# A change to a kernel

A Trainium2 kernel in raw Bass. Each change is traced through the code before it is run; then its result is given, and at the end why.

## The inputs

From the reference program:

~~~python
kernel_name = 'mk_decoder_postln_d2_seqx_r8_2e2f58'
~~~

The reference program's inputs, by name, type and shape:

~~~text
x: float32 [16, 128, 128]
ctx_1024: float32 [16, 120, 128]
mask_Bx1xSxS2_ik1: int32 [16, 1, 128, 120]
L0_attn_W_in: float32 [128, 512]
L0_attn_conv_w: float32 [256, 4]
L0_attn_conv_b: float32 [256]
L0_attn_W_x: float32 [256, 32]
L0_attn_W_dt: float32 [16, 256]
L0_attn_b_dt: float32 [256]
L0_attn_A_log: float32 [256, 16]
L0_attn_D: float32 [256]
L0_attn_W_out: float32 [256, 128]
L0_xattn_Wq: float32 [128, 128]
L0_xattn_bq: float32 [128]
L0_xattn_Wk: float32 [128, 128]
L0_xattn_bk: float32 [128]
L0_xattn_Wv: float32 [128, 128]
L0_xattn_bv: float32 [128]
L0_xattn_Wo: float32 [128, 128]
L0_xattn_bo: float32 [128]
L0_ffn_phi_w: float32 [2048, 128]
L0_ffn_phi_b: float32 [2048]
L0_ffn_expert_w: float32 [64, 128, 128]
L0_ffn_expert_b: float32 [64, 128]
L1_attn_past_kv: float32 [16, 8, 8]
L1_attn_W_qkv: float32 [128, 384]
L1_attn_gn_weight: float32 [16]
L1_attn_gn_bias: float32 [16]
L1_xattn_Wq: float32 [128, 128]
L1_xattn_bq: float32 [128]
L1_xattn_Wk: float32 [128, 128]
L1_xattn_bk: float32 [128]
L1_xattn_Wv: float32 [128, 128]
L1_xattn_bv: float32 [128]
L1_xattn_Wo: float32 [128, 128]
L1_xattn_bo: float32 [128]
L1_ffn_W_fc: float32 [512, 128]
L1_ffn_b_fc: float32 [512]
L1_ffn_A_fc: float32 [16, 128]
L1_ffn_B_fc: float32 [512, 16]
L1_ffn_W_proj: float32 [128, 512]
L1_ffn_b_proj: float32 [128]
L1_ffn_A_proj: float32 [16, 512]
L1_ffn_B_proj: float32 [128, 16]
~~~

## The kernel

This version passes the check below. Parts that the changes do not touch are left out, as marked.

~~~python
from contextlib import ExitStack
import numpy as np
import concourse.bass as bass
from concourse import mybir
from concourse.bass import ds
F32 = mybir.dt.float32
BF16 = mybir.dt.bfloat16
I32 = mybir.dt.int32
ALU = mybir.AluOpType
ACT = mybir.ActivationFunctionType
AX = mybir.AxisListType
NT, P, D = 16, 128, 128
# ... lines 13 to 18 left out
NE, PS = 64, 32
E = NE * PS
EC_N = E // P
FF, R = 512, 16
FC = FF // P
LN_EPS = 1e-5
# ... lines 25 to 29 left out
def build(nc, a, out):
    ctx = ExitStack()
    with ctx:
        def sb(name, shape, dt=F32):
            return ctx.enter_context(nc.sbuf_tensor(name, shape, dt))
        def sem(name):
            return ctx.enter_context(nc.semaphore(name))
        bank = ctx.enter_context(nc.psum_tensor("bank", [P, 8, 512], F32))
        arena = sb("arena", [P, NT * E])
        X = sb("X", [P, NT, D])
        slots = sb("slots", [P, 2, E])
# ... lines 41 to 47 stand in the diff
        mean_w = sb("mean_w", [P, P])
        hmask = sb("hmask", [P, NH])
        selcol = sb("selcol", [P, NS])
        mhalf = sb("mhalf", [P, 16])
        xs = sb("xs", [P, 2, D])
        xr = sb("xr", [P, 2, D])
        xT = sb("xT", [P, 2, 256])
        lny = sb("lny", [P, 2, GT, D])
        lnst = sb("lnst", [P, 2, GT, 6])
        lnmv = sb("lnmv", [P, 2, GT, 2])
        lnve = sb("lnve", [P, 2, GT])
        lnrs = sb("lnrs", [P, 2, GT])
        wa = sb("wa", [P, 2, 4, D])
        ab = sb("ab", [P, 2, 3])
# ... lines 62 to 72 stand in the diff
            off[0] += cols
            assert off[0] <= NT * E
            return v if dt == F32 else v.bitcast(dt)
        xconv = carve(NC * NT * P).rearrange("p (c n) -> p c n", c=NC)
        sz = carve(NC * NT * P).rearrange("p (c n) -> p c n", c=NC)
        dt_all = carve(NC * NT * P).rearrange("p (c n) -> p c n", c=NC)
        dtx_all = carve(NC * NT * P).rearrange("p (c n) -> p c n", c=NC)
        dA = carve(2 * 4 * GW).rearrange("p (b n) -> p b n", b=2)
        dBx = carve(2 * 4 * GW).rearrange("p (b n) -> p b n", b=2)
        Bs = carve(NT * P // 2, BF16)
# ... lines 83 to 117 left out
        on = carve(2 * D).rearrange("p (b n) -> p b n", b=2)
        oT = carve(2 * D).rearrange("p (b n) -> p b n", b=2)
        wraw = carve(4 * D).rearrange("p (i n) -> p i n", i=4)
        top_attn = off[0]
        EC = arena[:, :].rearrange("p (t e) -> p t e", t=NT)
        xtl = slotsT[:, 0, :, :]
# ... lines 124 to 132 stand in the diff
        rd = carve(2 * NH * P).rearrange("p (b h n) -> p b h n", b=2, h=NH)
        qkT = carve(2 * 2 * D).rearrange("p (b n) -> p b n", b=2)
        vpad = carve(2 * NH * 32).rearrange("p (b h n) -> p b h n", b=2, h=NH)
# ... lines 136 to 166 left out
        hT = carve(2 * FC * GW).rearrange("p (b c n) -> p b c n", b=2, c=FC)
        ld_const, ld_x, ld_mamba, ld_attn, ld_moe = (sem(f"ld_{n}") for n in ("const", "x", "mamba", "attn", "moe"))
        ld_eb, ld_ret, ld_xa1, ld_ffn = (sem(f"ld_{n}") for n in ("eb", "ret", "xa1", "ffn"))
# ... lines 170 to 176 stand in the diff
        m_tr, m_xT, m_mm, m_silu, m_silz = (sem(f"m_{n}") for n in ("tr", "xT", "mm", "silu", "silz"))
        m_wx, m_dtin, m_bs, m_dtp, m_abs, m_ln1, m_relu, m_dt, m_dtx = (sem(f"m_{n}") for n in ("wx", "dtin", "bs", "dtp", "abs", "ln", "relu", "dt", "dtx"))
        m_dA, m_dz, m_B, m_dBx, m_h, m_sum, m_y, m_o, m_A = (sem(f"m_{n}") for n in ("dA", "dz", "B", "dBx", "h", "sum", "y", "o", "A"))
        m_e, m_split = sem("m_e"), sem("m_split")
        a_xs, a_xr, a_tr, a_xT, a_qkv, a_qk, a_v, a_kexp, a_mb, a_esc = (sem(f"a_{n}") for n in ("xs", "xr", "tr", "xT", "qkv", "qk", "v", "kexp", "mb", "esc"))
# ... lines 182 to 189 stand in the diff
        f_w, f_wp, f_wt, f_wc, f_xs, f_tr, f_xT, f_h, f_g, f_o = (sem(f"f_{n}") for n in ("w", "wp", "wt", "wc", "xs", "tr", "xT", "h", "g", "o"))
        passed_dve, passed_act, passed_pool = sem("passed_dve"), sem("passed_act"), sem("passed_pool")
        block = ctx.enter_context(nc.Block())
        def tile(buf, t, k=1):
            v = buf[:, ds(t, k), :]
            return v.rearrange("p a n -> p (a n)") if k == 1 else v
# ... lines 196 to 206 left out
        def steps(eng, step):
# ... lines 208 to 212 left out
            for t in range(NT - 4, NT + 1):
                step(t // 2, t % 2)
        def ok(t):
            return not isinstance(t, int) or 0 <= t < NT
        def bc(ap, n):
            return ap.to_broadcast([ap.shape[0], ap.shape[1], n])
        def mid(ap, n):
            return ap.unsqueeze(1).to_broadcast([ap.shape[0], n, ap.shape[1]])
        def num(x):
            return isinstance(x, int)
        @block.sync
# ... lines 224 to 229 stand in the diff
            sp.dma_start(w_in, a["L0_attn_W_in"]).then_inc(ld_mamba, 16)
            sp.dma_start(cwb.rearrange("p d k -> p (d k)"),
                         a["L0_attn_conv_w"].rearrange("d k -> (d k)").partition_broadcast(P)).then_inc(ld_mamba, 16)
            for dst, name in ((convb, "L0_attn_conv_b"), (bdt, "L0_attn_b_dt"), (Dv, "L0_attn_D")):
                sp.dma_start(dst, a[name].rearrange("(c p) -> p c", p=P), allow_slow_non_contiguous=True).then_inc(ld_mamba, 16)
# ... lines 235 to 242 left out
            sp.dma_start(X[:, :, :], xt).then_inc(ld_x, 16)
            for g in range(2, G):
                sp.wait_ge(m_tr, g - 1)
                sp.dma_start(xs4[:, g % 2, :, :], xt[:, GT * g:GT * g + GT, :]).then_inc(ld_xs4[g % 2], 16)
            for i, n in enumerate(("Wq", "Wk", "Wv", "Wo")):
                sp.dma_start(wa[:, 0, i, :], a["L0_xattn_" + n]).then_inc(ld_attn, 16)
            for lay in range(2):
                for i, n in enumerate(("bq", "bk", "bv")):
                    sp.dma_start(ab[:, lay, i:i + 1], a[f"L{lay}_xattn_{n}"].rearrange("(p o) -> p o", o=1)).then_inc(ld_attn, 16)
                sp.dma_start(abr[:, lay, :], a[f"L{lay}_xattn_bo"].partition_broadcast(P)).then_inc(ld_attn, 16)
# ... lines 253 to 256 left out
            for row in (0, 64, 96):
                sp.dma_start(slots[row:row + 1, 0, :], pb_row).then_inc(ld_moe, 16)
            def attn_loads(lay):
                def step(j, par):
                    t, u = 2 * j + par, NT * lay + 2 * j + par
# ... lines 262 to 264 left out
                    if lay == 0:
                        if not (num(t) and t < 2):
                            sp.wait_ge(a_mb, t - 1)
# ... lines 268 to 282 stand in the diff
            sp.dma_start(kvl, a["L1_attn_past_kv"].rearrange("h d e -> (h d) e")).then_inc(ld_ret, 16)
            sp.dma_start(gnw, a["L1_attn_gn_weight"].partition_broadcast(P)).then_inc(ld_ret, 16)
            sp.dma_start(gnb, a["L1_attn_gn_bias"].partition_broadcast(P)).then_inc(ld_ret, 16)
# ... lines 286 to 288 left out
            sp.dma_start(bpr, a["L1_ffn_b_proj"].partition_broadcast(P)).then_inc(ld_ffn, 16)
# ... lines 290 to 298 left out
            for g in range(G):
                sp.wait_ge(x_ready, LN_FFN + g + 1)
                sp.dma_start(ot[:, GT * g:GT * g + GT, :], X[:, GT * g:GT * g + GT, :]).then_inc(stored, 16)
            sp.wait_ge(stored, 16 * OUT_DMAS)
        @block.gpsimd
        def _(pool):
            def ln_rstd(e, par, k):
                pool.wait_ge(lnmv_s, e + 1)
                pool.sem_inc(passed_pool, 1)
                pool.tensor_scalar(lnve[:, par, 0:k], lnmv[:, par, 0:k, 1], LN_EPS, None, ALU.add).then_inc(lnve_s, 1)
                pool.wait_ge(lnve_s, e + 1)
                pool.tensor_tensor(lnrs[:, par, 0:k], lnve[:, par, 0:k], mhalf[:, 0:k], ALU.pow).then_inc(lnrs_s, 1)
            pool.memset(mhalf[:, :], -0.5)
            pool.memset(mean_w[:, :], 1.0 / P)
            pool.memset(onesb[:, :], 1.0).then_inc(set_p, 1)
# ... lines 314 to 326 left out
            def attention(lay, ln0):
                def stage(t, par):
                    u = NT * lay + t
                    if not (num(u) and u < 2):
                        pool.wait_ge(a_tr, u - 1)
                    pool.tensor_copy(xs[:, par, :], tile(X, t)).then_inc(a_xs, 1)
# ... lines 333 to 335 left out
                def step(j, par):
                    t = 2 * j + par
                    u = NT * lay + t
                    if ok(t + 3):
                        stage(t + 3, 1 - par)
                    if ok(t):
                        if not (num(t) and t < 2):
                            pool.wait_ge(lny_s, ln0 + t - 1)
                        pool.tensor_tensor(xr[:, par, :], tile(X, t), abr[:, lay, :], ALU.add).then_inc(a_xr, 1)
                    if ok(t + 2):
                        pool.wait_ge(a_qk, u + 3)
                        if not (num(u) and u < 0):
                            pool.wait_ge(a_s, 2 * u + 2)
                        pool.tensor_tensor(kexp[:, par, :, :], mid(kT[:, par, :], NH), bc(hmask[:, :].unsqueeze(2), SK),
                                           ALU.mult).then_inc(a_kexp, 1)
# ... lines 351 to 397 stand in the diff
            pool.wait_ge(x_ready, LN_RET)
            pool.wait_ge(ld_ret, 16 * 5)
            def stage(t, par):
                if not (num(t) and t < 2):
                    pool.wait_ge(r_tr, t - 1)
                pool.tensor_copy(xs[:, par, :], tile(X, t)).then_inc(r_xs, 1)
            stage(0, 0)
            def step(j, par):
                t = 2 * j + par
                if ok(t + 3):
                    stage(t + 3, 1 - par)
                if ok(t):
                    if not (num(t) and t < 2):
                        pool.wait_ge(lny_s, LN_RET + t - 1)
                    pool.tensor_tensor(xr[:, par, :].rearrange("p (h e) -> p h e", e=HD), tile(X, t).rearrange("p (h e) -> p h e", e=HD),
                                       bc(gnb.unsqueeze(2), HD), ALU.add).then_inc(r_xr, 1)
                if ok(t + 2):
# ... lines 415 to 417 left out
                    pool.tensor_tensor(qexp[:, par, :, :], mid(qkT[:, par, 0:P], NH), bc(hmask[:, :].unsqueeze(2), P),
                                       ALU.mult).then_inc(r_qe, 1)
                if ok(t - 1):
                    pool.wait_ge(r_ve, t)
                    pool.tensor_tensor(gsc[:, 1 - par, 3:4], gsc[:, 1 - par, 2:3], mhalf[:, 0:1], ALU.pow).then_inc(r_rs, 1)
# ... lines 423 to 440 left out
        def _(act):
            A = act.activation
# ... lines 443 to 490 left out
            def attention(lay, ln0):
# ... lines 492 to 505 left out
                def step(j, par):
                    t = 2 * j + par
                    u = NT * lay + t
                    if ok(t + 2):
# ... lines 510 to 512 left out
                        act.copy(xT[:, par, 0:P + SK], bank[:, 1, 0:P + SK]).then_inc(a_xT, 1)
                    if ok(t + 1):
                        probs(u + 1, 1 - par, 0)
                    if ok(t - 1):
# ... lines 517 to 519 left out
                        act.copy(oT[:, 1 - par, :], bank[:, 1, 0:D]).then_inc(a_otc, 1)
                    if ok(t + 2):
# ... lines 522 to 526 left out
                        A(kT[:, par, :], bank[:, 0, P:P + SK], ACT.Identity, bias=ab[:, lay, 1:2]).then_inc(a_qk, 1)
# ... lines 528 to 532 left out
                    if ok(t):
# ... lines 534 to 538 left out
                        act.copy(poT[:, par, :, :], bank[:, 6, :].rearrange("p (r n) -> p r n", r=4)).then_inc(a_po, 1)
                steps(act, step)
            act.wait_ge(ld_attn, 16 * 12)
            attention(0, LN_XA0)
# ... lines 543 to 576 stand in the diff
                    for b in range(2):
                        act.wait_ge(c_tr, 4 * (t + 1) + b + 1)
                        if b == 0 and not (num(t) and t < 1):
                            act.wait_ge(c_y, t)
                        act.copy(slotsT[:, 1 - par, 4 * b:4 * b + 4, :], bank[:, b, :].rearrange("p (c n) -> p c n", c=4)).then_inc(c_ca, 1)
            steps(act, step)
            act.wait_ge(x_ready, LN_RET)
            def step(j, par):
                t = 2 * j + par
                if ok(t + 2):
# ... lines 587 to 589 left out
                    act.copy(xT[:, par, 0:P], bank[:, 1, 0:P]).then_inc(r_xT, 1)
# ... lines 591 to 595 left out
                    act.copy(qkT[:, par, :], bank[:, 0, 0:2 * P]).then_inc(r_qk, 1)
                if ok(t + 1):
# ... lines 598 to 600 left out
                    act.copy(crs[:, 1 - par, :], bank[:, 0, 3 * P:4 * P]).then_inc(r_crc, 1)
                if ok(t):
# ... lines 603 to 605 left out
                    act.copy(rpo[:, par, :, :], bank[:, 6, :].rearrange("p (r n) -> p r n", r=4)).then_inc(r_po, 1)
            steps(act, step)
            act.wait_ge(set_w, 7)
            act.copy(wa[:, 1, :, :], bank[:, 0, :].rearrange("p (i n) -> p i n", i=4)).then_inc(set_w, 1)
# ... lines 610 to 614 left out
            act.copy(bT[0:R, FF:FF + D], bank[0:R, 1, 0:D]).then_inc(f_wc, 1)
            act.wait_ge(f_wt, 3)
            act.copy(w1T, bank[:, 2, :]).then_inc(f_wc, 1)
            act.wait_ge(f_wt, 4)
            act.copy(w2T, bank[:, 3, :].rearrange("p (c n) -> p c n", c=FC)).then_inc(f_wc, 1)
            def step(j, par):
# ... lines 621 to 624 left out
                act.copy(fxT[:, par, :], bank[:, 0, :]).then_inc(f_xT, 1)
                for c in range(FC):
# ... lines 627 to 629 left out
                    A(hT[:, par, c, :], bank[:, 2 + c, :], ACT.Gelu, bias=bfcr[:, c:c + 1]).then_inc(f_g, 1)
            pairs(act, G, step)
        @block.vector
        def _(dve):
            TT, TS, STT, RED = dve.tensor_tensor, dve.tensor_scalar, dve.scalar_tensor_tensor, dve.tensor_reduce
            def ln_stats(e, par, acc, res, k):
                y = lny[:, par, 0:k, :] if k > 1 else lny[:, par, 0, :]
                TT(y, acc, res, ALU.add).then_inc(lny_s, 1)
                dve.wait_ge(lny_s, e + 1)
                for i in range(k):
                    ins = dve.bn_stats(lnst[:, par, i, :], lny[:, par, i, :])
                ins.then_inc(lnst_s, 1)
                dve.wait_ge(lnst_s, e + 1)
                dve.sem_inc(passed_dve, 1)
                for i in range(k):
                    ins = dve.bn_aggr(lnmv[:, par, i, :], lnst[:, par, i, :])
                ins.then_inc(lnmv_s, 1)
            def ln_norm(e, par, t, k):
                dve.wait_ge(lnrs_s, e + 1)
                for i in range(k):
                    ins = TS(tile(X, t + i), lny[:, par, i, :], lnmv[:, par, i, 0:1], lnrs[:, par, i:i + 1], ALU.subtract, ALU.mult)
# ... lines 651 to 657 stand in the diff
            for k in range(KC):
                ins = TT(wk[:, k, :], w_in[:, 0:DI], cwb[:, :, k], ALU.mult)
            ins.then_inc(set_v, 1)
            dve.wait_ge(m_A, 1)
            TS(Am, Am, -1.0, None, ALU.mult).then_inc(m_A, 1)
            for g in range(G):
                gw = slice(GW * g, GW * g + GW)
# ... lines 665 to 668 left out
                TT(bres, bank[:, 7, :], Bs[:, gw], ALU.subtract).then_inc(m_split, 1)
# ... lines 670 to 672 left out
                TT(Bs[96:128, gw], bres[96:128, :], Bs[96:128, gw], ALU.subtract).then_inc(m_bs, 1)
# ... lines 674 to 679 left out
                TT(dt_all[:, :, gw], sp_r, sp_l, ALU.add).then_inc(m_dt, 1)
                dve.wait_ge(m_dt, g + 1)
                TT(dtx_all[:, :, gw], dt_all[:, :, gw], xconv[:, :, gw], ALU.mult).then_inc(m_dtx, 1)
            dve.wait_ge(m_dtx, G)
            def quad(g, k):
# ... lines 685 to 688 left out
                TT(dBx[:, k % 2, :].rearrange("p (s n) -> p s n", s=4), bank[:, 0:4, :],
                   mid(dtx_all[:, c, ds(GW * g, GW)], 4), ALU.mult).then_inc(m_dBx, 1)
                dve.wait_ge(m_dz, kk + 1)
                dve.wait_ge(m_dBx, kk + 1)
                dve.tensor_tensor_scan(dBx[:, k % 2, :], dA[:, k % 2, :], dBx[:, k % 2, :], 0.0, ALU.mult, ALU.add).then_inc(m_h, 1)
# ... lines 694 to 714 left out
            def attention(lay, ln0):
# ... lines 716 to 740 left out
                def step(j, par):
# ... lines 742 to 745 left out
                    if ok(t - 1):
# ... lines 747 to 752 left out
                        TT(on[:, 1 - par, :].rearrange("p (h n) -> p h n", h=NH), o[:, :, 0:HD], bc(rden[:, 1 - par, :, :], HD), ALU.mult).then_inc(a_on, 1)
# ... lines 754 to 771 left out
            dve.memset(slots[:, 0, :], 0.0).then_inc(set_w, 1)
            attention(0, LN_XA0)
            dve.wait_ge(ld_moe, 64)
            dve.tensor_copy(phib[:, :], slots[:, 0, :]).then_inc(e_pb, 1)
            dve.wait_ge(e_pb, 1)
            TT(slots[:, 1, :], slots[:, 0, :], phib[:, :], ALU.subtract).then_inc(e_pb, 1)
            dve.wait_ge(e_pb, 2)
            dve.tensor_copy(phib[64:128, :], slots[64:128, 1, :]).then_inc(e_pb, 1)
            dve.wait_ge(e_pb, 3)
            TT(phib[96:128, :], slots[96:128, 1, :], phib[96:128, :], ALU.subtract).then_inc(e_pb, 1)
# ... lines 782 to 829 stand in the diff
                    for b in range(2, 4):
                        dve.wait_ge(c_tr, 4 * (t + 1) + b + 1)
                        if b == 2 and not (num(t) and t < 1):
# ... lines 833 to 836 left out
                if ok(t):
                    dve.wait_ge(c_y, t + 1)
                    ln_stats(LN_MOE + t, par, bank[:, 4 + par, 0:D], tile(X, t), 1)
            steps(dve, step)
            dve.wait_ge(ld_ret, 16 * 5)
            STT(kvbd.rearrange("p (h e) -> p h e", e=HD), mid(kvl, NH), float(NH * HD), bc(hmask[:, :].unsqueeze(2), HD), ALU.mult, ALU.mult).then_inc(set_v, 1)
            dve.memset(vpad[:, :, :, HD:32], 0.0)
            def decayed(t, par, hf):
# ... lines 845 to 847 left out
                TT(rd[:, par, 8 * hf:8 * hf + 8, :].rearrange("p (b h) n -> p b (h n)", b=2), bank[:, 2 + 2 * hf:4 + 2 * hf, :],
                   decay[:, 8 * hf:8 * hf + 8, :].rearrange("p (b h) n -> p b (h n)", b=2), ALU.mult).then_inc(r_rd, 1)
            def step(j, par):
# ... lines 851 to 854 left out
                if ok(t - 1):
                    dve.wait_ge(r_sel, t)
                    dve.wait_ge(r_crc, t)
                    TT(gr[:, q, :], bank[:, 7, 0:D], crs[:, q, :], ALU.add).then_inc(r_r, 1)
                    dve.wait_ge(r_r, t)
                    dve.bn_stats(gst[:, q, :], gr[:, q, :]).then_inc(r_st, 1)
                    dve.wait_ge(r_st, t)
                    dve.sem_inc(passed_dve, 1)
                    dve.bn_aggr(gmv[:, q, :], gst[:, q, :]).then_inc(r_mv, 1)
# ... lines 864 to 895 left out
            RED(amx[:, 1:2], wf2, AX.X, ALU.max, apply_absolute_value=True).then_inc(f_w, 1)
            dve.wait_ge(f_w, 2)
            TS(amx[:, 4:6], amx[:, 2:4], 1.0 / QMAX, None, ALU.mult).then_inc(f_wp, 1)
# ... lines 899 to 902 left out
            for i, (w, tq) in enumerate(((wf1.rearrange("p c n -> p (c n)"), tq1), (wf2, tq2))):
                TS(tq, w, amx[:, 6 + i:7 + i], ROUND, ALU.mult, ALU.add).then_inc(f_wp, 1)
                dve.wait_ge(f_wp, n + 1)
                TS(tq, tq, ROUND, QMAX, ALU.subtract, ALU.min).then_inc(f_wp, 1)
                dve.wait_ge(f_wp, n + 2)
                TS(tq, tq, -QMAX - 1.0, amx[:, 4 + i:5 + i], ALU.max, ALU.mult).then_inc(f_wp, 1)
                dve.wait_ge(f_wp, n + 3)
                TT(tq, tq, w, ALU.subtract).then_inc(f_wp, 1)
                dve.wait_ge(f_wp, n + 4)
                TT(w, w, tq, ALU.add).then_inc(f_wp, 1)
                n += 5
            TS(afc[0:R, :], afc[0:R, :], 2.0, None, ALU.mult)
            TS(apj[0:R, :], apj[0:R, :], 2.0, None, ALU.mult).then_inc(f_wp, 1)
# ... lines 916 to 923 left out
            ln_norm(LN_FFN + G - 1, 1, GT * (G - 1), GT)
        @block.tensor
# ... lines 926 to 932 stand in the diff
                pe.wait_ge(ld_xs4[par], 16 * (g // 2 + 1))
                if g >= 1:
                    pe.wait_ge(m_xT, g)
                for j in range(GT):
                    ins = pe.transpose(bank[:, 0, P * j:P * j + P], xs4[:, par, j, :], I)
# ... lines 938 to 945 left out
                for c in range(NC):
                    if g >= 1:
                        pe.wait_ge(m_silz, 2 * (g - 1) + c + 1)
                    MM(bank[:, 3 + c, :], w_in[:, DI + P * c:DI + P * c + P], xTp[:, par, :, KC - 1:], start=True, stop=True).then_inc(m_mm, 1)
            for g in range(G):
# ... lines 951 to 960 left out
                for c in range(NC):
                    MM(bank[:, 5 + c, :], wdt[0:R, P * c:P * c + P], dtin[0:R, :], start=True, stop=True).then_inc(m_dtp, 1)
# ... lines 963 to 999 left out
            def attention(lay, ln0):
# ... lines 1001 to 1015 left out
                def step(j, par):
# ... lines 1017 to 1047 left out
                    if ok(t - 1):
                        pe.wait_ge(a_otc, u)
                        MM(bank[:, 1, 0:D], oT[:, 1 - par, :], wo, start=True, stop=True).then_inc(a_out, 1)
# ... lines 1051 to 1075 left out
            for b in range(4):
                for i in range(4):
                    ins = pe.transpose(bank[:, b, P * i:P * i + P], phir[:, 4 * b + i, :], I)
                ins.then_inc(set_w, 1)
            pe.wait_ge(e_phi, 4)
            pe.wait_ge(e_pb, 4)
            def step(j, par):
                t = 2 * j + par
# ... lines 1084 to 1118 stand in the diff
                    pe.wait_ge(c_n, t + 2)
                    for b in range(4):
                        if not (num(t) and t < 0):
                            if b < 2:
                                pe.wait_ge(c_ca, 2 * t + b + 1)
# ... lines 1124 to 1130 stand in the diff
                        pe.wait_ge(lny_s, LN_MOE + t - 1)
                    pe.wait_ge(c_ca, 2 * t + 2)
                    pe.wait_ge(c_cv, 2 * t + 2)
                    for c in range(EC_N):
                        ins = MM(bank[:, 4 + par, 0:D], slotsT[:, par, c, :], Yt[:, c, :], start=(c == 0), stop=(c == EC_N - 1))
# ... lines 1136 to 1148 left out
            def step(j, par):
                t = 2 * j + par
                if ok(t + 2):
# ... lines 1152 to 1154 left out
                    pe.transpose(bank[:, 1, 0:P], xs[:, par, :], I).then_inc(r_tr, 1)
# ... lines 1156 to 1216 left out
            def up(g, par):
# ... lines 1218 to 1224 left out
                for c in range(FC):
                    if not (num(g) and g == 0):
                        pe.wait_ge(f_g, 4 * (g - 1) + c + 1)
                    MM(bank[:, 2 + c, :], w1T[:, P * c:P * c + P], fxT[:, par, :], start=True, stop=True).then_inc(f_h, 1)
# ... lines 1229 to 1243 left out
def shape_constants():
    p = np.arange(P)
    gamma = 1.0 - 2.0 ** (-5.0 - np.arange(NH, dtype=np.float64))
    diff = p[None, :] - p[:, None]
    decay = np.where(diff[:, None, :] >= 0, gamma[None, :, None] ** np.maximum(diff, 0)[:, None, :], 0.0)
    part = p[:, None]
    return {
        "c_ident": np.eye(P, dtype=np.float32),
        "c_hmask": (part // HD == np.arange(NH)[None, :]).astype(np.float32),
# ... lines 1253 to 1258 stand in the diff
    import numpy as _np
    import concourse.bacc as _bacc
    from concourse import mybir as _mybir
# ... lines 1262 to 1268 left out
    out = nc.dram_tensor("out_0", (NT, P, D), F32, kind="ExternalOutput").ap()
# ... lines 1270 to 1272 left out
~~~

## The check

Each version is built for the chip and then run in the instruction-level simulator with its race detector on. The run must end, and the outputs must be finite and agree with the reference within bounds. A version can fail by a data race, a semaphore race, a deadlock, NaN or inf, wrong values, a read of memory that it has not written, or a refusal by the build. The simulator fills memory that was never written with NaN and refuses most reads of bytes that still belong to an earlier tile. The race detector takes semaphore waits and drains, with what follows from them, as order. Queue order serves between TensorE's matmuls and transposes, except in the row-tile case below; on another engine it does not order a compute instruction's write after an earlier compute instruction's read, whatever the distance. It also counts as data races, when nothing orders them, two engines on one PSUM bank and 32-partition quadrant, reads included; two matmuls from different row tiles of one tiling mode into one bank and quadrant; and two Pool instructions in which different Q7 cores both read or both write the same 16 partitions, the cores being counted from each operand's start partition. A wait on an engine's compute instruction covers its earlier compute instructions. Most reads of SBUF or PSUM bytes last written under another tensor's name are refused, padding included.

## Change 1, to the kernel above

~~~diff
--- before.py
+++ after.py
@@ -41,7 +41,7 @@
         slotsT = sb("slotsT", [P, 2, EC_N, P])
         phiT = sb("phiT", [P, E])
         phib = sb("phib", [P, E], BF16)
-        Yt = sb("Yt", [P, EC_N, D])
+        spare = sb("spare", [P, E])
         ident = sb("ident", [P, P])
         identb = sb("identb", [P, P], BF16)
         onesb = sb("onesb", [P, P], BF16)
@@ -62,11 +62,12 @@
         abr = sb("abr", [P, 2, D])
         sel9 = sb("sel9", [P, 4 * (HD + 1)])
         sel8 = sb("sel8", [P, 4 * HD])
+        sel4 = sb("sel4", [P, P])
         rC = sb("rC", [P, NT, PS])
         mxn = sb("mxn", [P, 2, NE])
         mxp = sb("mxp", [P, 2, PS])
         rD = sb("rD", [P, 2, NE])
-        sm = sb("sm", [P, 96])
+        sm = sb("sm", [P, 96 + 4])
         off = [0]
         def carve(cols, dt=F32):
             v = arena[:, off[0]:off[0] + cols]
@@ -124,9 +125,15 @@
         xtlT = slotsT[:, 1, :, :]
         phir = slotsT[:, 0, :, :]
         lgc = slotsT[:, :, :, :].rearrange("p b c n -> p b (c n)")
-        fold = Yt[:, 0:12, :].rearrange("p c n -> p (c n)")
-        moe_y = slots[:, 0, :].rearrange("p (c n) -> p c n", c=EC_N)
-        ew = slots[:, 1, :].rearrange("p (b e n) -> p b e n", b=4, e=4)
+        fold = spare[:, 0:E // 2]
+        Yt = phiT[:, :].rearrange("p (c n) -> p c n", c=EC_N)
+        ring = [b.rearrange("p (k e n) -> p k e n", k=4, e=4) for b in (slots[:, 0, :], slots[:, 1, :], spare[:, :])]
+        RING = 4 * len(ring)
+        bve, bnm, brs, bof = (sm[:, 32 + EC_N * i:32 + EC_N * (i + 1)] for i in range(4))
+        def in_place(t):
+            return isinstance(t, int) and t < 3
+        def ew(c):
+            return ring[c % RING // 4][:, c % 4, :, :]
         off[0] = 0
         decay = carve(NH * P).rearrange("p (h n) -> p h n", h=NH)
         qexp = carve(2 * NH * P).rearrange("p (b h n) -> p b h n", b=2, h=NH)
@@ -170,7 +177,7 @@
         ld_xs4 = [sem("ld_xs4_0"), sem("ld_xs4_1")]
         ld_ctx = [sem("ld_ctx0"), sem("ld_ctx1")]
         ld_mask = [sem("ld_mask0"), sem("ld_mask1")]
-        ld_ew = [sem(f"ld_ew{i}") for i in range(4)]
+        ld_ew = [sem(f"ld_ew{i}") for i in range(3)]
         stored = sem("stored")
         set_v, set_p, set_w = sem("set_v"), sem("set_p"), sem("set_w")
         lny_s, lnst_s, lnmv_s, lnve_s, lnrs_s, x_ready = (sem(n) for n in ("ln_y", "ln_stats", "ln_mv", "ln_ve", "ln_rstd", "x_ready"))
@@ -182,8 +189,8 @@
         a_s, a_max, a_sub, a_exp, a_pt, a_ptc, a_pv, a_po, a_sel = (sem(f"a_{n}") for n in ("s", "max", "sub", "exp", "pt", "ptc", "pv", "po", "sel"))
         a_rden, a_on, a_ot, a_otc, a_out, a_flag, a_bvo, a_bias = (sem(f"a_{n}") for n in ("rden", "on", "ot", "otc", "out", "flag", "bvo", "bias"))
         e_xs, e_tr, e_xT, e_log, e_lgc, e_mxp, e_mxn, e_subD, e_subC, e_expD, e_expC = (sem(f"e_{n}") for n in ("xs", "tr", "xT", "log", "lgc", "mxp", "mxn", "subD", "subC", "expD", "expC"))
-        e_sum, e_sumC, e_rD, e_rC, e_Dn, e_xt, e_pb, e_phi, e_fold1, e_fold2 = (sem(f"e_{n}") for n in ("sum", "sumC", "rD", "rC", "Dn", "xt", "pb", "phi", "fold1", "fold2"))
-        y_clip, y_mv, y_ve, y_n, y_tanh, y_tr, y_trc, y_mm, y_out = (sem(f"y_{n}") for n in ("clip", "mv", "ve", "n", "tanh", "tr", "trc", "mm", "out"))
+        e_sum, e_sumC, e_rD, e_rC, e_Dn, e_xt, e_pb, e_phi, e_fold, e_sum32 = (sem(f"e_{n}") for n in ("sum", "sumC", "rD", "rC", "Dn", "xt", "pb", "phi", "fold", "sum32"))
+        y_xt, y_clip, y_mv, y_ve, y_tanh, y_tr, y_trc, y_mm, y_out = (sem(f"y_{n}") for n in ("xt", "clip", "mv", "ve", "tanh", "tr", "trc", "mm", "out"))
         c_n, c_tr, c_ca, c_cv, c_y = (sem(f"c_{n}") for n in ("n", "tr", "ca", "cv", "y"))
         r_xs, r_xr, r_tr, r_xT, r_qkv, r_cr, r_qk, r_crc, r_v, r_qe, r_s, r_rd, r_pv, r_po, r_sel = (sem(f"r_{n}") for n in ("xs", "xr", "tr", "xT", "qkv", "cr", "qk", "crc", "v", "qe", "s", "rd", "pv", "po", "sel"))
         r_r, r_st, r_mv, r_m1, r_d, r_v2, r_m2, r_ve, r_rs, r_t1, r_t2 = (sem(f"r_{n}") for n in ("r", "st", "mv", "m1", "d", "v2", "m2", "ve", "rs", "t1", "t2"))
@@ -224,6 +231,7 @@
         def _(sp):
             for dst, name in ((ident, "c_ident"), (hmask, "c_hmask"), (selcol, "c_selcol"), (sel9, "c_sel9"), (sel8, "c_sel8")):
                 sp.dma_start(dst[:, :], a[name]).then_inc(ld_const, 16)
+            sp.dma_start(sel4[0:4, :], a["c_sel4"]).then_inc(ld_const, 16)
             xt = a["x"].rearrange("t p d -> p t d")
             sp.dma_start(xs4[:, 0, :, :], xt[:, 0:GT, :]).then_inc(ld_xs4[0], 16)
             sp.dma_start(xs4[:, 1, :, :], xt[:, GT:2 * GT, :]).then_inc(ld_xs4[1], 16)
@@ -268,15 +276,14 @@
                         sp.dma_start(maskb[:, par, :], tile(a["mask_Bx1xSxS2_ik1"].rearrange("t o q k -> q t (o k)"), t)).then_inc(ld_mask[par], 16)
                 pairs(sp, NT, step)
             attn_loads(0)
-            sp.wait_ge(e_xt, NT)
-            ebv = a["L0_ffn_expert_b"].rearrange("(c n) h -> n c h", n=4)
-            for n in range(4):
-                sp.dma_start(moe_y[32 * n:32 * n + 32, :, :], ebv[n].partition_broadcast(PS)).then_inc(ld_eb, 16)
+            sp.wait_ge(e_log, 4 * NT)
+            sp.dma_start(phiT[0:4, :].rearrange("p (c h) -> p c h", c=EC_N), a["L0_ffn_expert_b"].rearrange("(c n) h -> n c h", n=4)).then_inc(ld_eb, 16)
+            sp.wait_ge(y_xt, 4)
             ewv = a["L0_ffn_expert_w"].rearrange("(c n) d h -> c d n h", n=4)
             for c in range(EC_N):
-                if c >= 4:
-                    sp.wait_ge(y_mm, c - 3)
-                sp.dma_start(ew[:, c % 4, :, :], ewv[c]).then_inc(ld_ew[c % 4], 16)
+                if c >= RING:
+                    sp.wait_ge(y_mm, c - RING + 1)
+                sp.dma_start(ew(c), ewv[c]).then_inc(ld_ew[c % 3], 16)
             sp.wait_ge(x_ready, LN_RET)
             sp.dma_start(decay, a["c_decay"]).then_inc(ld_ret, 16)
             sp.dma_start(wqkv, a["L1_attn_W_qkv"]).then_inc(ld_ret, 16)
@@ -351,47 +358,47 @@
                     if ok(t - 1):
                         ln_rstd(ln0 + t - 1, 1 - par, 1)
                 steps(pool, step)
-            pool.wait_ge(ld_const, 80)
+            pool.wait_ge(ld_const, 96)
             attention(0, LN_XA0)
             pool.wait_ge(x_ready, LN_MOE)
-            def moe_stage(t, par):
-                if not (num(t) and t < 2):
-                    pool.wait_ge(e_tr, t - 1)
-                pool.tensor_copy(xs[:, par, :], tile(X, t)).then_inc(e_xs, 1)
-            moe_stage(0, 0)
             def step(j, par):
                 t = 2 * j + par
-                if ok(t + 3):
-                    moe_stage(t + 3, 1 - par)
+                if ok(t + 1):
+                    pool.wait_ge(e_mxp, t + 2)
+                    pool.tensor_tensor(tile(EC, t + 1).rearrange("p (n s) -> p n s", s=PS), lgc[:, 1 - par, :].rearrange("p (n s) -> p n s", s=PS),
+                                       mid(mxp[:, 1 - par, :], NE), ALU.subtract).then_inc(e_subC, 1)
                 if ok(t):
-                    pool.wait_ge(e_expC, t + 1)
-                    if not (num(t) and t == 0):
-                        pool.wait_ge(e_sumC, t)
-                    c = tile(EC, t)
-                    pool.tensor_tensor(fold[:, 0:E // 2], c[:, 0:E // 2], c[:, E // 2:E], ALU.add).then_inc(e_fold1, 1)
-                    pool.wait_ge(e_fold1, t + 1)
-                    pool.tensor_tensor(fold[:, E // 2:3 * E // 4], fold[:, 0:E // 4], fold[:, E // 4:E // 2], ALU.add).then_inc(e_fold2, 1)
                     pool.wait_ge(e_rD, t + 1)
                     v = slots[:, par, :].rearrange("p (n s) -> p n s", s=PS)
                     pool.tensor_tensor(v, v, bc(rD[:, par, :].unsqueeze(2), PS), ALU.mult).then_inc(e_Dn, 1)
                 if ok(t + 1):
-                    pool.wait_ge(e_mxp, t + 2)
-                    pool.tensor_tensor(tile(EC, t + 1).rearrange("p (n s) -> p n s", s=PS), lgc[:, 1 - par, :].rearrange("p (n s) -> p n s", s=PS),
-                                       mid(mxp[:, 1 - par, :], NE), ALU.subtract).then_inc(e_subC, 1)
+                    pool.wait_ge(e_expC, t + 2)
+                    if not (num(t) and t < 0):
+                        pool.wait_ge(e_sum32, t + 1)
+                    c = tile(EC, t + 1)
+                    pool.tensor_tensor(fold, c[:, 0:E // 2], c[:, E // 2:E], ALU.add).then_inc(e_fold, 1)
             steps(pool, step)
-            pool.wait_ge(y_mv, 2)
-            pool.tensor_scalar(sm[:, 64:80], sm[:, 32:64].rearrange("p (c n) -> p c n", n=2)[:, :, 1], LN_EPS, None, ALU.add).then_inc(y_ve, 1)
-            pool.wait_ge(y_ve, 1)
-            pool.tensor_tensor(sm[:, 80:96], sm[:, 64:80], mhalf[:, :], ALU.pow).then_inc(y_ve, 1)
-            pool.wait_ge(y_out, 1)
+            for b in range(4):
+                mv = sm[:, 8 * b:8 * b + 8].rearrange("p (c n) -> p c n", n=2)
+                k = slice(4 * b, 4 * b + 4)
+                pool.wait_ge(y_mv, 2 * b + 2)
+                pool.tensor_scalar(bve[:, k], mv[:, :, 1], LN_EPS, None, ALU.add)
+                pool.tensor_scalar(bnm[:, k], mv[:, :, 0], -1.0, None, ALU.mult).then_inc(y_ve, 1)
+                pool.wait_ge(y_ve, 3 * b + 1)
+                pool.tensor_tensor(brs[:, k], bve[:, k], mhalf[:, 0:4], ALU.pow).then_inc(y_ve, 1)
+                pool.wait_ge(y_ve, 3 * b + 2)
+                pool.tensor_tensor(bof[:, k], bnm[:, k], brs[:, k], ALU.mult).then_inc(y_ve, 1)
+            pool.wait_ge(e_rC, NT)
             def step(j, par):
                 t = 2 * j + par
                 if ok(t + 2):
-                    if not (num(t) and t < 0):
+                    if num(t) and t == 1:
+                        pool.wait_ge(y_mm, EC_N)
+                    if not (num(t) and t < 2):
                         pool.wait_ge(c_tr, 4 * t + 4)
-                    pool.tensor_tensor(slots[:, par, :].rearrange("p (n s) -> p n s", s=PS),
-                                       tile(EC, t + 2).rearrange("p (n s) -> p n s", s=PS),
-                                       mid(tile(rC, t + 2), NE), ALU.mult).then_inc(c_n, 1)
+                    v = tile(EC, t + 2).rearrange("p (n s) -> p n s", s=PS)
+                    dst = v if in_place(t + 2) else slots[:, par, :].rearrange("p (n s) -> p n s", s=PS)
+                    pool.tensor_tensor(dst, v, mid(tile(rC, t + 2), NE), ALU.mult).then_inc(c_n, 1)
                 if ok(t):
                     ln_rstd(LN_MOE + t, par, 1)
             steps(pool, step)
@@ -543,34 +550,46 @@
             for b in range(4):
                 act.wait_ge(set_w, 3 + b)
                 act.copy(phiT[:, 512 * b:512 * b + 512], bank[:, b, :]).then_inc(e_phi, 1)
+            def stage(t, par):
+                if not (num(t) and t < 2):
+                    act.wait_ge(e_tr, t - 1)
+                    act.sem_inc(passed_act, 1)
+                act.copy(xs[:, par, :], tile(X, t)).then_inc(e_xs, 1)
+            stage(0, 0)
             def step(j, par):
                 t = 2 * j + par
                 if ok(t + 2):
                     act.wait_ge(e_tr, t + 3)
                     if not (num(t) and t < 0):
                         act.wait_ge(e_log, 4 * t + 4)
-                    act.copy(xT[:, par, 0:P], bank[:, 0, 0:P]).then_inc(e_xT, 1)
-                if ok(t + 1):
-                    act.wait_ge(e_subD, t + 2)
-                    A(slots[:, 1 - par, :], slots[:, 1 - par, :], ACT.Exp).then_inc(e_expD, 1)
-                if ok(t + 2):
+                    act.copy(xT[:, par, 0:P], bank[:, 2, 0:P]).then_inc(e_xT, 1)
                     if not (num(t) and t < 0):
                         act.wait_ge(e_subD, t + 1)
                         act.wait_ge(e_subC, t + 1)
                     for b in range(4):
                         act.wait_ge(e_log, 4 * (t + 2) + b + 1)
-                        act.copy(lgc[:, par, 512 * b:512 * b + 512], bank[:, b, :]).then_inc(e_lgc, 1)
+                        act.copy(lgc[:, par, 512 * b:512 * b + 512], bank[:, b % 2, :]).then_inc(e_lgc, 1)
                 if ok(t + 1):
                     act.wait_ge(e_subC, t + 2)
                     act.sem_inc(passed_act, 1)
                     A(tile(EC, t + 1), tile(EC, t + 1), ACT.Exp).then_inc(e_expC, 1)
+                    act.wait_ge(e_subD, t + 2)
+                    A(slots[:, 1 - par, :], slots[:, 1 - par, :], ACT.Exp).then_inc(e_expD, 1)
+                if ok(t + 3):
+                    stage(t + 3, 1 - par)
             steps(act, step)
-            act.wait_ge(y_n, 1)
-            A(xtl, xtl, ACT.Tanh).then_inc(y_tanh, 1)
-            for b in range(4):
+            def xtl_T(b):
                 act.wait_ge(y_tr, b + 1)
                 act.copy(xtlT[:, 4 * b:4 * b + 4, :], bank[:, b, :].rearrange("p (c n) -> p c n", c=4)).then_inc(y_trc, 1)
-            act.wait_ge(y_out, 1)
+            for b in range(4):
+                act.wait_ge(y_ve, 3 * b + 3)
+                for c in range(4 * b, 4 * b + 4):
+                    ins = A(xtl[:, c, :], xtl[:, c, :], ACT.Tanh, bias=bof[:, c:c + 1], scale=brs[:, c:c + 1])
+                ins.then_inc(y_tanh, 1)
+                if b > 0:
+                    xtl_T(b - 1)
+            xtl_T(3)
+            act.wait_ge(y_out, 4)
             def step(j, par):
                 t = 2 * j + par
                 if ok(t + 1):
@@ -651,7 +670,7 @@
                 ins.then_inc(x_ready, 1)
             dve.memset(wx, 0.0).then_inc(set_w, 1)
             dve.memset(xTp[:, :, :, 0:KC - 1], 0.0)
-            dve.wait_ge(ld_const, 80)
+            dve.wait_ge(ld_const, 96)
             dve.tensor_copy(identb[:, :], ident[:, :])
             dve.tensor_copy(sel, bc(selcol[:, :].unsqueeze(2), P))
             dve.wait_ge(ld_mamba, 16 * 12)
@@ -782,48 +801,46 @@
             dve.wait_ge(e_pb, 4)
             def step(j, par):
                 t = 2 * j + par
+                lg = lgc[:, 1 - par, :].rearrange("p (n s) -> p n s", s=PS)
+                if ok(t + 1):
+                    dve.wait_ge(e_lgc, 4 * (t + 1) + 4)
+                    if not (num(t) and t < 1):
+                        dve.wait_ge(e_rC, t)
+                    RED(mxp[:, 1 - par, :], lg.rearrange("p n s -> p s n"), AX.X, ALU.max).then_inc(e_mxp, 1)
                 if ok(t):
                     dve.wait_ge(e_expD, t + 1)
                     RED(mxn[:, par, :], slots[:, par, :].rearrange("p (n s) -> p n s", s=PS), AX.X, ALU.add).then_inc(e_sum, 1)
                     dve.wait_ge(e_sum, t + 1)
                     dve.reciprocal(rD[:, par, :], mxn[:, par, :]).then_inc(e_rD, 1)
                 if ok(t + 1):
-                    lg = lgc[:, 1 - par, :].rearrange("p (n s) -> p n s", s=PS)
-                    dve.wait_ge(e_lgc, 4 * (t + 1) + 4)
                     if not (num(t) and t < 1):
-                        dve.wait_ge(e_rC, t)
                         dve.wait_ge(e_rD, t)
-                    RED(mxp[:, 1 - par, :], lg.rearrange("p n s -> p s n"), AX.X, ALU.max).then_inc(e_mxp, 1)
                     RED(mxn[:, 1 - par, :], lg, AX.X, ALU.max).then_inc(e_mxn, 1)
                     dve.wait_ge(e_mxn, t + 2)
                     if not (num(t) and t < 1):
                         dve.wait_ge(e_xt, t)
                     TT(slots[:, 1 - par, :].rearrange("p (n s) -> p n s", s=PS), lg, bc(mxn[:, 1 - par, :].unsqueeze(2), PS), ALU.subtract).then_inc(e_subD, 1)
                 if ok(t):
-                    dve.wait_ge(e_fold2, t + 1)
-                    RED(mxp[:, par, :], fold[:, E // 2:3 * E // 4].rearrange("p (n s) -> p s n", s=PS), AX.X, ALU.add).then_inc(e_sumC, 1)
+                    dve.wait_ge(e_sum32, t + 1)
+                    RED(mxp[:, par, :], bank[:, 3, :].rearrange("p (n s) -> p s n", s=PS), AX.X, ALU.add).then_inc(e_sumC, 1)
                     dve.wait_ge(e_sumC, t + 1)
                     dve.reciprocal(tile(rC, t), mxp[:, par, :]).then_inc(e_rC, 1)
             steps(dve, step)
-            dve.wait_ge(e_xt, NT)
-            TS(xtl, bank[:, 4:8, :].rearrange("p b (c n) -> p (b c) n", n=D), -33000.0, 65000.0, ALU.max, ALU.min).then_inc(y_clip, 1)
-            dve.wait_ge(y_clip, 1)
             bst = lny[:, :, :, :].rearrange("p b j n -> p (b j n)")[:, 0:EC_N * 6].rearrange("p (c n) -> p c n", n=6)
-            bmv = sm[:, 32:64].rearrange("p (c n) -> p c n", n=2)
-            for c in range(EC_N):
-                ins = dve.bn_stats(bst[:, c, :], xtl[:, c, :])
-            ins.then_inc(y_mv, 1)
-            dve.wait_ge(y_mv, 1)
-            for c in range(EC_N):
-                ins = dve.bn_aggr(bmv[:, c, :], bst[:, c, :])
-            ins.then_inc(y_mv, 1)
-            dve.wait_ge(y_ve, 2)
-            for c in range(EC_N):
-                ins = TS(xtl[:, c, :], xtl[:, c, :], bmv[:, c, 0:1], sm[:, 80 + c:81 + c], ALU.subtract, ALU.mult)
-            ins.then_inc(y_n, 1)
-            dve.wait_ge(y_mm, EC_N)
-            dve.wait_ge(ld_eb, 64)
-            TT(Yt[:, :, :], bank[:, 4:8, :].rearrange("p b (c n) -> p (b c) n", n=D), moe_y, ALU.add).then_inc(y_out, 1)
+            for b in range(4):
+                dve.wait_ge(y_xt, b + 1)
+                TS(xtl[:, 4 * b:4 * b + 4, :], bank[:, 4 + b, :].rearrange("p (c n) -> p c n", n=D), -33000.0, 65000.0, ALU.max, ALU.min).then_inc(y_clip, 1)
+                dve.wait_ge(y_clip, b + 1)
+                for c in range(4 * b, 4 * b + 4):
+                    ins = dve.bn_stats(bst[:, c, :], xtl[:, c, :])
+                ins.then_inc(y_mv, 1)
+                dve.wait_ge(y_mv, 2 * b + 1)
+                for c in range(4 * b, 4 * b + 4):
+                    ins = dve.bn_aggr(sm[:, 2 * c:2 * c + 2], bst[:, c, :])
+                ins.then_inc(y_mv, 1)
+            for b in range(4):
+                dve.wait_ge(y_mm, 4 * b + 4)
+                dve.tensor_copy(Yt[:, 4 * b:4 * b + 4, :], bank[:, 4 + b, :].rearrange("p (c n) -> p c n", n=D)).then_inc(y_out, 1)
             def step(j, par):
                 t = 2 * j + par
                 if ok(t + 1):
@@ -926,7 +943,7 @@
         def _(pe):
             MM = pe.matmul
             I = ident[:, :]
-            pe.wait_ge(ld_const, 80)
+            pe.wait_ge(ld_const, 96)
             pe.wait_ge(set_v, 1)
             for g in range(G):
                 par = g % 2
@@ -1084,35 +1101,53 @@
                 if ok(t + 2):
                     pe.wait_ge(e_xs, t + 3)
                     if not (num(t) and t < -1):
-                        pe.wait_ge(e_lgc, 4 * (t + 1) + 1)
-                    pe.transpose(bank[:, 0, 0:P], xs[:, par, :], I).then_inc(e_tr, 1)
+                        pe.wait_ge(e_xT, t + 2)
+                    pe.transpose(bank[:, 2, 0:P], xs[:, par, :], I).then_inc(e_tr, 1)
                 if ok(t - 1):
                     pe.wait_ge(e_Dn, t)
                     for c in range(EC_N):
                         ins = MM(bank[:, 4 + c // 4, P * (c % 4):P * (c % 4) + P], slots[:, 1 - par, P * c:P * c + P], tile(X, t - 1),
                                  start=(num(t) and t == 1 and c % 4 == 0), stop=(num(t) and t == NT), skip_group_check=True)
-                    ins.then_inc(e_xt, 1)
+                        if num(t) and t == NT and c % 4 == 3:
+                            ins.then_inc(y_xt, 1)
+                    if not (num(t) and t == NT):
+                        ins.then_inc(e_xt, 1)
                 if ok(t + 2):
                     pe.wait_ge(e_xT, t + 3)
                     for b in range(4):
-                        if b > 0 and not (num(t) and t < -1):
-                            pe.wait_ge(e_lgc, 4 * (t + 1) + b + 1)
-                        MM(bank[:, b, :], xT[:, par, 0:P], phiT[:, 512 * b:512 * b + 512], start=True, stop=False)
-                        MM(bank[:, b, :], onesb[:, :], phib[:, 512 * b:512 * b + 512], start=False, stop=True).then_inc(e_log, 1)
+                        if b > 1 or not (num(t) and t < -1):
+                            pe.wait_ge(e_lgc, 4 * (t + 2) + b - 1)
+                        MM(bank[:, b % 2, :], xT[:, par, 0:P], phiT[:, 512 * b:512 * b + 512], start=True, stop=False)
+                        MM(bank[:, b % 2, :], onesb[:, :], phib[:, 512 * b:512 * b + 512], start=False, stop=True).then_inc(e_log, 1)
+                if ok(t):
+                    pe.wait_ge(e_fold, t + 1)
+                    if not (num(t) and t < 1):
+                        pe.wait_ge(e_sumC, t)
+                    MM(bank[:, 3, :], I, fold[:, 0:512], start=True, stop=False)
+                    MM(bank[:, 3, :], I, fold[:, 512:1024], start=False, stop=True).then_inc(e_sum32, 1)
             steps(pe, step)
-            pe.wait_ge(y_tanh, 1)
+            pe.wait_ge(ld_eb, 16)
             for b in range(4):
+                pe.wait_ge(y_clip, b + 1)
+                MM(bank[:, 4 + b, :], sel4[0:4, :], phiT[0:4, 512 * b:512 * b + 512], start=True, stop=False, skip_group_check=True)
+            pe.wait_ge(e_rC, NT)
+            def experts(b):
+                pe.wait_ge(y_trc, b + 1)
+                for c in range(4 * b, 4 * b + 4):
+                    pe.wait_ge(ld_ew[c % 3], 16 * (c // 3 + 1))
+                    for n in range(4):
+                        ins = MM(bank[32 * n:32 * n + 32, 4 + b, P * (c % 4):P * (c % 4) + P], xtlT[:, c, 32 * n:32 * n + 32], ew(c)[:, n, :],
+                                 start=False, stop=True, skip_group_check=True)
+                    ins.then_inc(y_mm, 1)
+            for b in range(4):
+                pe.wait_ge(y_tanh, b + 1)
                 for i in range(4):
                     ins = pe.transpose(bank[:, b, P * i:P * i + P], xtl[:, 4 * b + i, :], I)
                 ins.then_inc(y_tr, 1)
-            pe.wait_ge(y_trc, 4)
-            for c in range(EC_N):
-                pe.wait_ge(ld_ew[c % 4], 16 * (c // 4 + 1))
-                for n in range(4):
-                    ins = MM(bank[32 * n:32 * n + 32, 4 + c // 4, P * (c % 4):P * (c % 4) + P], xtlT[:, c, 32 * n:32 * n + 32], ew[:, c % 4, n, :],
-                             start=True, stop=True, skip_group_check=True)
-                ins.then_inc(y_mm, 1)
-            pe.wait_ge(y_out, 1)
+                if b > 0:
+                    experts(b - 1)
+            experts(3)
+            pe.wait_ge(y_out, 4)
             def step(j, par):
                 t = 2 * j + par
                 if ok(t + 1):
@@ -1124,7 +1159,8 @@
                             else:
                                 pe.wait_ge(c_cv, 2 * t + b - 2 + 1)
                         for i in range(4):
-                            ins = pe.transpose(bank[:, b, P * i:P * i + P], slots[:, 1 - par, P * (4 * b + i):P * (4 * b + i) + P], I)
+                            src = EC[:, t + 1, :] if in_place(t + 1) else slots[:, 1 - par, :]
+                            ins = pe.transpose(bank[:, b, P * i:P * i + P], src[:, P * (4 * b + i):P * (4 * b + i) + P], I)
                         ins.then_inc(c_tr, 1)
                 if ok(t):
                     if not (num(t) and t < 2):
@@ -1253,6 +1289,7 @@
         "c_selcol": ((part >= 32) & (part % 32 == np.arange(NS)[None, :])).astype(np.float32),
         "c_sel9": ((p % 32 < HD + 1)[:, None] & ((HD + 1) * (p // 32) + p % 32)[:, None].__eq__(np.arange(4 * (HD + 1))[None, :])).astype(np.float32),
         "c_sel8": ((p % 32 < HD)[:, None] & (HD * (p // 32) + p % 32)[:, None].__eq__(np.arange(4 * HD)[None, :])).astype(np.float32),
+        "c_sel4": (np.arange(P)[None, :] // PS == np.arange(4)[:, None]).astype(np.float32),
         "c_decay": decay.astype(np.float32),
     }
 def kernel(**inputs):
~~~

### Trace

1. Hunks, in order.
- Tensors: `Yt` becomes `spare`; `sel4` is added; `sm` goes from 96 to 100 columns.
- Views: `fold` is in `spare`, `Yt` views `phiT`. `ring` holds 12 expert slots (`slots[0]`, `slots[1]`, `spare`). `bve/bnm/brs/bof` lie in `sm` 32:96, and `in_place` is new.
- Semaphores: `ld_ew` goes from 4 to 3. `e_fold`, `e_sum32` and `y_xt` are new.
- SP: a sixth constant DMA; expert bias goes to `phiT[0:4]`; expert loads wait only from c = 12.
- Pool: staging is removed, the second fold is removed, statistics go in four groups, and `c_n` is in place for three tiles.
- ACT: stages `xs`, uses logit banks 0 and 1 and transposed bank 2, fuses the normalisation into Tanh.
- DVE: reordered; sum read from bank 3; clip and stats per bank; `Yt` copied per bank.
- PE: bank 2 transpose, two-bank logits, fold matmuls, bias matmul, interleaved experts.
- `ld_const` waits go from 80 to 96.

2. Does SBUF still fit?
- Large tensors: arena 131072, X 8192, slots 16384, slotsT 16384, phiT 8192, phib 4096, spare 8192. That makes 192512.
- ident through mean_w add 1536; hmask, selcol and mhalf about 192; xs, xr and xT 4096; lny 4096; the LN statistics 320; wa 4096; ab 32. That makes 206880.
- abr 1024, sel9 160, sel8 128, sel4 512, rC 2048, mxn/mxp/rD 1280 and sm 416 bring it to about 212448.
- The Trainium skill's SBUF page gives about 208 KiB usable. It fits by a few hundred bytes, with NS taken as 16.

3. `ld_const` has six DMAs, 96 in total, and the three printed waits ask for 96. Only `sel4[0:4]` is written and only `sel4[0:4]` is read.

4. Does ACT read X before it is normalised, now that Pool's `wait_ge(x_ready, LN_MOE)` no longer guards staging? `stage(0,0)` and `stage(1,1)` follow attention(0) on ACT. There the copy of tile 15's `oT` comes from PE and from DVE's `a_on`, late in the DVE queue and after the norms of the first tiles. The exact waits are left out. From step -1 on, stage(2) follows `wait_ge(e_subD, 1)`, an increment after DVE's whole attention, so every later tile is covered. For slot reuse, `xs(t)` waits `e_tr, t-1`, which is the transpose of tile t-2.

5. Logit banks. For tile t+2, b = 0 waits `e_lgc, 4*(t+2)-1`, the previous tile's b = 2 copy, and b = 1 waits 4(t+2), its b = 3 copy. b = 2 and 3 wait for this tile's own b = 0 and 1. At t = -2 only b = 0 and 1 skip, and `e_phi, 4` covers them. Bank 2: at t = -1 the wait is `e_xT, 1`, tile 0 copied. Bank 3: `e_sumC, t` precedes sum t. No collision.

6. Is there a cycle among the reordered steps? Take step 5.
- PE: transpose 7; D of tile 4 needs `e_Dn` 5 from Pool step 4; logits 7; then fold 5 needs `e_fold` 6 from Pool step 4.
- ACT: `lgc(7)` needs `e_subD` and `e_subC` at 6, both made in step 4.
- DVE: `mxp(6)`, then sum 5 from expD of ACT step 4, then `subD(6)` after `e_xt` 5, then `e_sum32` 6 from PE.
- Pool: `subC(6)`, `Dn(5)`, then fold(6) after `e_expC` 7 and `e_sum32` 6.

Each wait points backwards. At the tail, `e_xt` reaches 15 while the largest DVE wait is 14. `y_xt` gets four increments at t = 16.

7. WAR in those loops. `fold(t+1)` waits `e_sum32, t+1`. `mxp` is reused after `e_rC, t`; its overwrite by the sum follows `e_sum32`, which follows Pool's `subC(t)`. `rD[par]` at t = 2 follows `e_xt` 1, after `Dn(0)`. Folding 2048 to 1024 and then to 512 keeps s modulo 32, and the RED covers 16 groups.

8. Statistics. For b = 1, `y_mv` reaches 4 and Pool waits for 4. `y_ve` 4, 5, 6 are produced and waited in order. `bof = -mean*rstd`, so Tanh computes tanh((x-mean)·rstd), matching ScalarE's func(scale·in+bias). `xtl` overlays `lgc`; `y_xt` follows `e_Dn` 16, after Pool's last `subC` and DVE's last reads.

9. Bias. The load into `phiT[0:4]` waits `e_log, 64`, all logit reads done. `sel4` sends row p//32 to partition p, and column block c carries expert 4c+n. `start=True` sets the bits of bank 4+b after `y_clip`. Expert matmuls with `start=False` then add, as the PSUM page says of set bits. K = 4 and K = 128 differ in tiling mode, and `y_tr` to `y_trc` puts the bias before the experts. `Yt` overwrites `phiT` only after `y_mm`, past all four bias reads.

10. The expert loads are next: `if c >= RING: sp.wait_ge(y_mm, c - RING + 1)` and `.then_inc(ld_ew[c % 3], 16)`. Slot reuse is sound: c = 12 takes slot 0 and waits `y_mm` 1. Completion is another matter. After `y_xt` 4 SP issues c = 0 to 11 with nothing between them. `ld_ew[0]` is incremented by c = 0, 3, 6 and 9, all in flight at once; `ld_ew[1]` by 1, 4, 7, 10; `ld_ew[2]` by 2, 5, 8, 11.

11. PE's first wait is `pe.wait_ge(ld_ew[0], 16 * (0 // 3 + 1))`, value 16. Can something other than c = 0 meet it? Each DMA posts sixteen separate increments. The Trainium skill's "DMA: Bandwidth & Descriptors" states that completion is not FIFO per issuing engine, and that with two DMAs in flight on one semaphore the later one's increments can fill the earlier one's count. So c = 3 can supply part or all of the 16 while `ew(0)` is still landing. The old code waited `y_mm, c - 3` before reusing `ld_ew[c % 4]`, so each semaphore had one load in flight. Nothing printed restores that; `ld_attn` (192) and `ld_const` (96), also shared by several loads, are waited for at their total.

12. Remaining places. Pool's in-place tiles 0 to 2 follow `e_rC, NT`. Tile 3 goes to `slots[1]` at t = 1 after `y_mm, EC_N`, and tile 5 waits `c_tr` 16, past tile 3. PE reads EC for tiles 0 to 2. PE and ACT wait `y_out` 4 before reusing banks and `slotsT`. The prefix of `steps` is left out, but `t == 1` was already needed as a number.

13. Weighing: space, banks, bias and loop order close. The fault is the wait on `ld_ew[c % 3]` with four loads outstanding per semaphore: a count that different DMAs' increments can meet. The unordered read of `ew(c)` is its consequence, so the forecast names the semaphore race first. The residual doubt is how strictly the detector treats loads of one queue.

Verdict before the run: it fails with a semaphore race (chance of passing: 17 in 100).

### Result

The version failed with a semaphore race.

~~~text
SemaphoreRace: PE (I-5667) waits for semaphore $115 ld_ew0 >= 16, which can be met by SP (I-132) (incremented it to 16) and also by SP (I-141) (incremented it to 64): on hardware the wait may pass after either.
~~~

## Trying a fix

Steps 10 and 11 found this. PE's I-5667 is the first expert wait, `ld_ew0 >= 16`; SP's I-132 is the load reaching 16, and I-141 the one reaching 64, the fourth load (c = 9) on the same semaphore. One total per four-slot buffer repairs it.

~~~diff
--- before.py
+++ after.py
@@ -284,5 +284,5 @@
                 if c >= RING:
                     sp.wait_ge(y_mm, c - RING + 1)
-                sp.dma_start(ew(c), ewv[c]).then_inc(ld_ew[c % 3], 16)
+                sp.dma_start(ew(c), ewv[c]).then_inc(ld_ew[c % RING // 4], 16)
             sp.wait_ge(x_ready, LN_RET)
             sp.dma_start(decay, a["c_decay"]).then_inc(ld_ret, 16)
@@ -1134,6 +1134,6 @@
             def experts(b):
                 pe.wait_ge(y_trc, b + 1)
+                pe.wait_ge(ld_ew[b % len(ring)], 64 * (b // len(ring) + 1))
                 for c in range(4 * b, 4 * b + 4):
-                    pe.wait_ge(ld_ew[c % 3], 16 * (c // 3 + 1))
                     for n in range(4):
                         ins = MM(bank[32 * n:32 * n + 32, 4 + b, P * (c % 4):P * (c % 4) + P], xtlT[:, c, 32 * n:32 * n + 32], ew(c)[:, n, :],
~~~

Groups 0 to 2 each wait for 64, the whole of four loads on their own semaphore. Loads 12 to 15 are issued only after `y_mm`, hence after the wait for 64 on `ld_ew[0]`, and group 3 waits for 128. Those loads need `y_mm` 1 to 4 only, all from group 0, so no cycle forms. No semaphore or byte is added. A fault hidden behind this one, in `sm` or another left-out use, is the remaining risk. Chance of passing: 84 in 100.

The patched version passed the check.

The run bears out the cause: with one total per buffer, no race is reported. The patch cures the fault. It keeps the twelve-slot ring and three semaphores, and gives up an overlap: a group's first expert now waits for all four of its loads, where PE could start on one while the others landed. The two changed lines were tested together, and the patched version was not run on a chip.

## Why change 1 failed

The deciding rule is behind the message: for a wait on loads still in flight, an increment of a further load that the wait does not count races with it when it is ordered neither after the wait nor after the increments that the wait counted. The load c = 9 is issued with no wait after c = 0, so its increments are ordered after neither. The DMA page supports it: completion is not FIFO per issuing engine, and in-flight DMAs that share a semaphore can fill each other's count. Before the change, `sp.wait_ge(y_mm, c - 3)` kept one load in flight per `ld_ew[c % 4]`.

A chip could be harmed: the page reports stale data on trn2 for this pattern, and PE could multiply by expert weights that had not landed. That outcome is not run here.

The trace in hindsight. The forecast was right, and by the reported cause; steps 10 and 11 decided it. Step 11 went too far in saying that c = 3 can supply all of the 16 while `ew(0)` is still landing. By the DMA page both loads, of 128 partitions, use all 16 engines, and each engine's increment lands after its earlier writes, so c = 3 can then supply only a part, which is enough for the race. Step 4 rested on left-out waits when it placed the copy of tile 15's `oT` after the norms of the first tiles, and step 2 took NS as 16. The result settles step 13's doubt: the detector does object to loads of one SP queue sharing a semaphore when the wait is for an intermediate count and the loads that it leaves out are ordered neither after the wait nor after the increments that it counts. The patched version still shares one among four loads, but waits for their total, and passes.

To carry over. When a change deepens a DMA prefetch ring, count how many loads can be in flight on each completion semaphore at each of the consumer's waits. A count of whole loads is safe to wait for when every load that it leaves out is ordered after the wait or after the increments that it counts; where several loads are outstanding with no such order, wait for the total of all of them.
